# A change to a kernel

A Trainium2 kernel in raw Bass. Each change is traced through the code before it is run; then its result is given, and at the end why.

## The inputs

From the reference program:

~~~python
kernel_name = 'mk_conv_seq_d4_conv_nchw192_c4b22f'
~~~

The reference program's inputs, by name, type and shape:

~~~text
x: float32 [8, 192, 64, 64]
L0_conv_ln_g: float32 [192]
L0_conv_ln_b: float32 [192]
L0_conv_p1_w: float32 [192, 192]
L0_conv_p1_b: float32 [192]
L0_conv_p2in_w: float32 [192, 192]
L0_conv_p2in_b: float32 [192]
L0_conv_dw_w: float32 [192, 1, 3, 3]
L0_conv_dw_b: float32 [192]
L0_conv_x_proj_w: float32 [4, 44, 192]
L0_conv_dt_proj_w: float32 [4, 192, 12]
L0_conv_dt_proj_b: float32 [4, 192]
L0_conv_A_log: float32 [4, 192, 16]
L0_conv_Dp: float32 [4, 192]
L0_conv_on_g: float32 [192]
L0_conv_on_b: float32 [192]
L0_conv_ca_w1: float32 [12, 192]
L0_conv_ca_b1: float32 [12]
L0_conv_ca_w2: float32 [192, 12]
L0_conv_ca_b2: float32 [192]
L1_conv_norm_w: float32 [192]
L1_conv_norm_b: float32 [192]
L1_conv_w_in: float32 [384, 192]
L1_conv_ssm_in_w: float32 [384, 192]
L1_conv_x_proj_w: float32 [4, 28, 192]
L1_conv_dt_w: float32 [4, 192, 12]
L1_conv_dt_b: float32 [4, 192]
L1_conv_A_logs: float32 [768, 8]
L1_conv_Ds: float32 [768]
L1_conv_out_norm_w: float32 [192]
L1_conv_out_norm_b: float32 [192]
L1_conv_ssm_out_w: float32 [192, 192]
L1_conv_w_out: float32 [192, 192]
L2_conv_x_proj_weight: float32 [4, 38, 192]
L2_conv_dt_projs_weight: float32 [4, 192, 6]
L2_conv_dt_projs_bias: float32 [4, 192]
L2_conv_A_logs: float32 [768, 16]
L2_conv_Ds: float32 [768]
L2_conv_ln_g: float32 [1, 192, 1, 1]
L2_conv_ln_b: float32 [1, 192, 1, 1]
L3_conv_w1: float32 [64, 192]
L3_conv_b1: float32 [64]
L3_conv_w2: float32 [64, 64]
L3_conv_b2: float32 [64]
L3_conv_w3: float32 [192, 192]
L3_conv_b3: float32 [192]
L3_conv_wpos: float32 [64, 1, 3, 3]
L3_conv_bpos: float32 [64]
L3_conv_wse1: float32 [4, 64]
L3_conv_wse2: float32 [64, 4]
~~~

## The kernel

This version passes the check below. Parts that the changes do not touch are left out, as marked.

~~~python
# ... lines 1 to 5 stand in the diff
ALU = mybir.AluOpType
ACT = mybir.ActivationFunctionType
AX = mybir.AxisListType
F32 = mybir.dt.float32
BF16 = mybir.dt.bfloat16
NIMG, C, H, W = 8, 192, 64, 64
L = H * W
HC = C // 2
T = 512
NCH = L // T
ROWS = T // W
K = 4
NS = 16
CG = 128 // NS
NG = C // CG
NGH = NG // 2
NQ = C // 32
# ... lines 23 to 25 left out
CB = 64
WINS = ((4, 16, 16), (8, 8, 8), (12, 5, 9))
# ... lines 28 to 34 left out
PRE_W, PRE_N = columns([("p1", 2 * C), ("p2", 2 * C), ("g", 2), ("b", 2), ("p1b", 2), ("p2b", 2),
                        ("dw", 18), ("dwb", 2), ("D", 2 * K), ("mean", HC)])
SCAN_W, SCAN_N = columns([("wb", 2 * K * 128), ("wc", 2 * K * 128), ("dtb", 2 * K)])
RANK_N = 2 * K * C
L1_W, L1_N = columns([("win", 2 * C), ("ssmin", 4 * C), ("wx2", 2 * C), ("xb", 2 * 32), ("xc", 2 * 32),
                      ("xd", 2 * K * DTR1), ("dtb", 2 * K), ("D", 2 * K), ("g", 2), ("b", 2),
                      ("og", 2), ("ob", 2), ("so", 2 * C), ("wo", 2 * C), ("mean", HC),
                      ("l0g", 2), ("l0b", 2), ("ca1", 2 * 12)])
# ... lines 43 to 51 stand in the diff
    def __init__(self, arena):
        self.arena, self.at = arena, 0
    def take(self, partitions, n):
        a = self.arena[0:partitions, self.at:self.at + n]
        self.at += n
        assert self.at <= self.arena.shape[1], self.at
        return a
# ... lines 59 to 62 left out
def top_half(ap):
    if len(ap.shape) == 2:
        return ap.bitcast(BF16).rearrange("p (t two) -> p t two", two=2)[:, :, 1]
    return ap.bitcast(BF16).rearrange("p h (t two) -> p h t two", two=2)[:, :, :, 1]
def conv192(pe, ps, banks, w, x, first=True, last=True):
    for j, bank in enumerate(banks):
        for h in range(2):
            m = pe.matmul(ps[0:HC, bank, :], w[:, h, j * HC:(j + 1) * HC], x[:, h, :],
                          start=first and h == 0, stop=last and h == 1)
    return m
LN_SEMS = "ln_mean ln_centered ln_square ln_var ln_std ln_rstd ln_normed ln_out"
# ... lines 74 to 81 left out
def ln_dve(v, S, i, ps, x, xc, rstd, gain):
    v.wait_ge(S.ln_mean, i + 1)
    for h in range(2):
        m = v.tensor_tensor(xc[:, h, :], x[:, h, :], ps[0:HC, 0, :], ALU.subtract)
# ... lines 86 to 89 left out
    for h in range(2):
        m = v.scalar_tensor_tensor(xc[:, h, :], xc[:, h, :], gain[:, h:h + 1], rstd, ALU.mult, ALU.mult)
    m.then_inc(S.ln_normed, 1)
def ln_act(act, S, i, ps, xc, sq, rstd, eps, bias, out):
    act.wait_ge(S.ln_centered, i + 1)
    act.activation(sq, xc, ACT.Square).then_inc(S.ln_square, 1)
# ... lines 96 to 98 left out
    for h in range(2):
        m = act.activation(out[:, h, :], xc[:, h, :], ACT.Identity, bias=bias[:, h:h + 1])
    m.then_inc(S.ln_out, 1)
def layer0_before(nc, t, b):
    cv = Carver(t.arena)
    wt = cv.take(HC, PRE_N)
    w = {n: wt[:, a:e] for n, (a, e) in PRE_W.items()}
# ... lines 106 to 108 left out
    xc, sq, xn, gate = (halves(cv.take(HC, 2 * T), T) for _ in range(4))
    rstd = cv.take(HC, T)
    dsum = cv.take(HC, 2)
    x, xs, ps = halves(t.ys[0:HC, :], L), halves(t.xs[0:HC, :], L), t.ps
    with ExitStack() as stack:
        S = semaphores(nc, stack, LN_SEMS + " weights image cleared gate_conv branch_conv gate_done gate_stored "
                       "branch_padded taps_summed silu_done dsum_done init_done")
# ... lines 116 to 123 stand in the diff
                sp.wait_ge(S.gate_stored, 16 * NCH)
            @block.gpsimd
            def _(pool):
                nc.gpsimd.memset(pad, 0.0).then_inc(S.cleared, 1)
            @block.tensor
            def _(pe):
                pe.wait_ge(S.weights, 16)
                pe.wait_ge(S.image, 16)
# ... lines 132 to 140 left out
            def _(act):
                act.wait_ge(S.cleared, 1)
                with act.Fori(0, NCH) as i:
                    act.wait_ge(S.branch_conv, i)
                    ln_act(act, S, i, ps, xc, sq, rstd, t.eps, w["b"], xn)
# ... lines 146 to 156 left out
                for h in range(2):
                    act.wait_ge(S.taps_summed, 9 * (h + 1))
                    act.activation(xs[:, h, :], xs[:, h, :], ACT.Silu, bias=w["dwb"][:, h:h + 1])\
                       .then_inc(S.silu_done, 1)
            @block.vector
            def _(v):
                v.wait_ge(S.weights, 16)
                v.wait_ge(S.image, 16)
                v.tensor_reduce(dsum, w["D"].rearrange("p (h k) -> p h k", h=2), AX.X, ALU.add).then_inc(S.dsum_done, 1)
                with v.Fori(0, NCH) as i:
                    v.wait_ge(S.ln_out, i)
                    ln_dve(v, S, i, ps, chunk(x, i), xc, rstd, w["g"])
                v.wait_ge(S.branch_padded, NCH)
                for h in range(2):
                    acc = xs[:, h, :].rearrange("p (y x) -> p y x", x=W)
                    for k in range(9):
                        tap = pad[:, h, k // 3:k // 3 + H, k % 3:k % 3 + W]
                        if k:
                            v.wait_ge(S.taps_summed, 9 * h + k)
                            v.scalar_tensor_tensor(acc, tap, taps[:, h, k:k + 1], acc, ALU.mult, ALU.add)\
                             .then_inc(S.taps_summed, 1)
                        else:
                            v.tensor_scalar(acc, tap, taps[:, h, 0:1], None, ALU.mult).then_inc(S.taps_summed, 1)
                v.wait_ge(S.dsum_done, 1)
                for h in range(2):
                    v.wait_ge(S.silu_done, h + 1)
                    v.tensor_scalar(x[:, h, :], xs[:, h, :], dsum[:, h:h + 1], None, ALU.mult).then_inc(S.init_done, 1)
        end_phase(nc, S)
def as_rows(ap2):
    return ap2.rearrange("p (y x) -> p y x", x=W)
def scan_layer(nc, t, rank, w_scan, w_rank, w_alog, cols):
    NSTEP = K * NCH
    cv = Carver(t.arena)
    wt = cv.take(HC, SCAN_N)
    wb, wc = (wt[:, slice(*SCAN_W[n])].rearrange("p (k h m) -> p k h m", k=K, h=2) for n in ("wb", "wc"))
    dtb = wt[:, slice(*SCAN_W["dtb"])].rearrange("p (h k) -> p h k", h=2)
    wz = cv.take(HC, 2 * K * C).rearrange("p (k h o) -> p k h o", k=K, h=2)
    neg_a = cv.take(128, K * NG)
# ... lines 195 to 201 stand in the diff
    ranks = ranks.rearrange("p (w k c) -> p w k c", w=2, k=K)
    xs, ys, ps = halves(t.xs[0:HC, :], L), halves(t.ys[0:HC, :], L), t.ps
    dt, dt1, dt2 = (parts[:, 0, r] for r in range(3))
    dx, dx1, dx2 = (parts[:, 1, r] for r in range(3))
    e_buf, log_buf, relu_buf, poly_buf = dx1, dt, dt2, dx2
    DBANK, XBANK, YBANK, PBANK = 0, 2, 4, 6
# ... lines 208 to 211 left out
    def flip(ap, k):
        return ap if k < 2 else ap[:, ::-1]
    def px(ap2, k, i):
        lines = ap2.rearrange("p (y x) -> p x y", x=W) if cols[k] else as_rows(ap2)
        return lines[:, bass.ds(i * ROWS, ROWS), :]
    def shape(ap2):
        return as_rows(ap2)
    with ExitStack() as stack:
        S = semaphores(nc, stack, "weights a_exp a_ready wz_made wz_ready z_ready b_made c_made absz expz logz sqz reluz "
                       "poly big logs dt_made dx_made dt_r1 dx_r1 dt_r2 dx_r2 b_ready c_ready "
                       "dt_spread dx_spread decay u_made h_made hc_made summed y_added")
        stacked = [stack.enter_context(nc.semaphore(f"stacked{q}")) for q in range(NQ)]
# ... lines 224 to 241 left out
        with nc.Block() as block:
            @block.sync
            def _(sp):
                sp.dma_start(wt, w_scan).then_inc(S.weights, 16)
                sp.dma_start(ranks, w_rank.rearrange("p (w k c) -> p w k c", w=2, k=K)).then_inc(S.weights, 16)
                sp.dma_start(neg_a, w_alog).then_inc(S.weights, 16)
                def stack_parts(s):
                    sp.wait_ge(S.dt_r2, s + 1)
# ... lines 250 to 255 stand in the diff
                                         parts[32 * j:32 * j + 32, :, r, h, :]).then_inc(stacked[q], 16)
                def first_stacks():
                    sp.wait_ge(S.dt_r2, 1)
                    sp.wait_ge(S.dx_r2, 1)
                    for q in range(NQ):
                        h, j = q // 3, q % 3
                        for r in range(3):
                            sp.dma_start(stacks[32 * r:32 * r + 32, :, q, :],
                                         parts[32 * j:32 * j + 32, :, r, h, :]).then_inc(stacked[q], 16)
                run(sp, lambda k, i, s, prev, nxt: nxt and stack_parts(s + 1), first_stacks, lambda: None)
            @block.tensor
            def _(pe):
                pe.wait_ge(S.weights, 48)
# ... lines 269 to 276 left out
                def prepare_z(k, i, s):
                    pe.wait_ge(S.b_ready, s)
                    pe.wait_ge(S.c_ready, s)
                    for o in range(2):
                        for h in range(2):
                            m = pe.matmul(shape(ps[0:HC, PBANK + o, :]), wz[:, k, h, o * HC:(o + 1) * HC],
                                          px(xs[:, h, :], k, i), start=h == 0, stop=h == 1)
                    m.then_inc(S.z_ready, 1)
                def prepare_bc(k, i, s):
                    pe.wait_ge(S.absz, s + 1)
                    pe.wait_ge(S.reluz, s + 1)
                    for n, (wm, made) in enumerate(((wb, S.b_made), (wc, S.c_made))):
                        for h in range(2):
# ... lines 290 to 303 stand in the diff
                    pe.wait_ge(sem, s * NG + (g - ahead + 1))
                def sum_states(s, g):
                    half, n = g // NGH, g % NGH
                    if n == 0:
                        pe.wait_ge(S.y_added, 2 * s + half - 1) if not (isinstance(s, int) and 2 * s + half < 2) else None
                    pe.wait_ge(S.hc_made, s * NG + g + 1)
                    off = (NGH - 1 - n) * CG
# ... lines 311 to 318 stand in the diff
                            sum_states(s - 1, NG + g - LAG)
                        if nxt and g == 5:
                            prepare_z(*nxt, s + 1)
                        if nxt and g == 11:
                            prepare_bc(*nxt, s + 1)
# ... lines 324 to 326 left out
                def tail():
                    for g in range(NG - LAG, NG):
# ... lines 329 to 331 left out
            def _(act):
                act.wait_ge(S.weights, 48)
# ... lines 334 to 338 left out
                def softplus(k, s):
                    act.wait_ge(S.z_ready, s + 1)
                    if not isinstance(s, int) or s:
                        for q in range(NQ):
                            act.wait_ge(stacked[q], 48 * s)
# ... lines 344 to 354 left out
                def copy_b(s):
                    act.wait_ge(S.b_made, s + 1)
                    if not isinstance(s, int) or s:
                        act.wait_ge(S.u_made, s * NG)
                    act.activation(b_rep, ps[:, PBANK, :], ACT.Copy).then_inc(S.b_ready, 1)
                def copy_c(s):
                    act.wait_ge(S.c_made, s + 1)
                    if not isinstance(s, int) or s:
                        act.wait_ge(S.hc_made, s * NG)
                    act.activation(c_rep, ps[:, PBANK + 1, :], ACT.Copy).then_inc(S.c_ready, 1)
                def body(k, i, s, prev, nxt):
                    for g in range(NG):
                        if g == 1:
                            copy_c(s)
                        act.wait_ge(S.dt_spread, s * NG + g + 1)
                        bank = ps[:, DBANK + g % 2, :]
                        act.activation(bank, bank, ACT.Exp, scale=neg_a[:, k * NG + g:k * NG + g + 1])\
# ... lines 372 to 380 left out
            @block.vector
            def _(v):
                v.wait_ge(S.a_exp, 1)
                v.tensor_scalar(neg_a, neg_a, -1.0, None, ALU.mult).then_inc(S.a_ready, 1)
                def make_u(s, g):
# ... lines 386 to 392 stand in the diff
                    if not isinstance(s, int) or s:
                        v.wait_ge(S.hc_made, (s - 1) * NG + g + 1)
# ... lines 395 to 401 stand in the diff
                    v.wait_ge(S.logz, s + 1)
                    v.scalar_tensor_tensor(log_buf, e_buf, SMALL, log_buf, ALU.is_ge, ALU.mult).then_inc(S.big, 1)
                    v.wait_ge(S.big, s + 1)
                    v.wait_ge(S.poly, s + 1)
                    v.tensor_tensor(dt, log_buf, poly_buf, ALU.max).then_inc(S.logs, 1)
                def split(s, v0, v1, v2, made, r1, r2):
                    v.wait_ge(made, s + 1)
                    v.tensor_tensor(v1, v0, top_half(v0), ALU.subtract).then_inc(r1, 1)
                    v.wait_ge(r1, s + 1)
                    v.tensor_tensor(v2, v1, top_half(v1), ALU.subtract).then_inc(r2, 1)
                def add_y(pk, pi, s, half):
                    v.wait_ge(S.summed, s * NG + NGH * (half + 1))
                    dst = px(ys[:, half, :], pk, pi)
                    v.tensor_tensor(dst, dst, shape(ps[0:HC, YBANK + half, :]), ALU.add).then_inc(S.y_added, 1)
                def body(k, i, s, prev, nxt):
                    make_u(s, 0)
                    for g in range(NG):
                        if g + 1 < NG:
# ... lines 420 to 427 left out
                        if nxt and g == 14:
                            split(s + 1, dt, dt1, dt2, S.dt_made, S.dt_r1, S.dt_r2)
                        if nxt and g == 17:
                            split(s + 1, dx, dx1, dx2, S.dx_made, S.dx_r1, S.dx_r2)
                def warm():
                    logs(0)
                    split(0, dt, dt1, dt2, S.dt_made, S.dt_r1, S.dt_r2)
                    split(0, dx, dx1, dx2, S.dx_made, S.dx_r1, S.dx_r2)
                run(v, body, warm, lambda: add_y(*place(NSTEP - 1), NSTEP - 1, 1))
            @block.gpsimd
            def _(pool):
                def combine(k, i, s):
# ... lines 440 to 445 left out
                    for h in range(2):
                        m = pool.tensor_tensor(shape(dx[:, h, :]), shape(dt[:, h, :]), px(xs[:, h, :], k, i), ALU.mult)
                    m.then_inc(S.dx_made, 1)
                def body(k, i, s, prev, nxt):
                    for g in range(NG):
                        if g == 0:
                            pool.wait_ge(S.c_ready, s + 1)
                        pool.wait_ge(S.h_made, s * NG + g + 1)
                        if not (isinstance(s, int) and s == 0 and g < 3):
                            pool.wait_ge(S.summed, s * NG + (g - 2))
                        pool.tensor_tensor(hc[:, g % 3, :], hs[:, g, :], c_rep, ALU.mult).then_inc(S.hc_made, 1)
# ... lines 457 to 459 left out
        for q in range(NQ):
            nc.gpsimd.sem_clear(stacked[q])
        end_phase(nc, S)
def layer0_after(nc, t, b):
    cv = Carver(t.arena)
    wt = cv.take(HC, L1_N)
    w = {n: wt[:, a:e] for n, (a, e) in L1_W.items()}
    ca1 = w["ca1"].rearrange("p (h m) -> p h m", h=2)
    ca2 = cv.take(12, C)
    cab = cv.take(HC, 3)
    xc, sq, yn, gate = (halves(cv.take(HC, 2 * T), T) for _ in range(4))
    rstd = cv.take(HC, T)
    mean, hid, att = cv.take(HC, 2), cv.take(12, 1), cv.take(HC, 2)
    xs, ys, ps = halves(t.xs[0:HC, :], L), halves(t.ys[0:HC, :], L), t.ps
    with ExitStack() as stack:
        S = semaphores(nc, stack, LN_SEMS + " weights gate_loaded image gated mean_done hid_made hid_done att_made att_done added")
# ... lines 476 to 485 stand in the diff
            @block.tensor
            def _(pe):
                pe.wait_ge(S.weights, 48)
                with pe.Fori(0, NCH) as i:
                    pe.wait_ge(S.ln_rstd, i)
# ... lines 491 to 496 left out
                for h in range(2):
                    m = pe.matmul(ps[0:HC, 3 + h, 0:1], ca2[:, h * HC:(h + 1) * HC], hid, start=True, stop=True)
                m.then_inc(S.att_made, 1)
            @block.scalar
            def _(act):
                act.wait_ge(S.weights, 48)
                with act.Fori(0, NCH) as i:
                    act.wait_ge(S.gated, i)
                    ln_act(act, S, i, ps, xc, sq, rstd, t.eps, w["l0b"], yn)
                act.wait_ge(S.hid_made, 1)
                act.activation(hid, ps[0:12, 2, 0:1], ACT.Relu, bias=cab[0:12, 2:3], scale=1.0 / L).then_inc(S.hid_done, 1)
                act.wait_ge(S.att_made, 1)
                for h in range(2):
                    act.activation(att[:, h:h + 1], ps[0:HC, 3 + h, 0:1], ACT.Sigmoid, bias=cab[:, h:h + 1])\
                       .then_inc(S.att_done, 1)
            @block.vector
            def _(v):
                v.wait_ge(S.weights, 48)
                with v.Fori(0, NCH) as i:
                    v.wait_ge(S.ln_out, i)
                    ln_dve(v, S, i, ps, chunk(ys, i), xc, rstd, w["l0g"])
                    v.wait_ge(S.ln_out, i + 1)
                    v.wait_ge(S.gate_loaded, 16 * (i + 1))
                    v.tensor_tensor(chunk(ys, i), yn, gate, ALU.mult).then_inc(S.gated, 1)
                v.wait_ge(S.gated, NCH)
                v.tensor_reduce(mean, ys, AX.X, ALU.add).then_inc(S.mean_done, 1)
                v.wait_ge(S.image, 16)
                for h in range(2):
                    v.wait_ge(S.att_done, h + 1)
                    v.scalar_tensor_tensor(xs[:, h, :], ys[:, h, :], att[:, h:h + 1], xs[:, h, :], ALU.mult, ALU.add)\
                     .then_inc(S.added, 1)
        end_phase(nc, S)
def layer1(nc, t):
    cv = Carver(t.arena)
    wt = cv.take(HC, L1_N)
    w = {n: wt[:, a:e] for n, (a, e) in L1_W.items()}
    half2 = lambda n: w[n].rearrange("p (h o) -> p h o", h=2)
    win, ssmin, wx2, so, wo = (half2(n) for n in ("win", "ssmin", "wx2", "so", "wo"))
    xb, xcw, xd, dtb, dd = (half2(n) for n in ("xb", "xc", "xd", "dtb", "D"))
    dtw = cv.take(K * DTR1, K * C).rearrange("p (k c) -> p k c", k=K)
    pick = cv.take(K * DS1, K * HC).rearrange("p (k c) -> p k c", k=K)
    wu = cv.take(HC, 4 * C).rearrange("p (h o) -> p h o", h=2)
    xc, sq, xn, xss, z, sx2, ez, rz, gain, term = (halves(cv.take(HC, 2 * T), T) for _ in range(10))
    rstd = cv.take(HC, T)
    dsum, dsum2 = cv.take(HC, 2), cv.take(HC, 2)
    ddp = cv.take(HC, 2 * K)
    rows_b, bc, rows_dt = cv.take(K * DS1, T), cv.take(K * DS1, T), cv.take(K * DTR1, T)
    xs, ys, ps = halves(t.xs[0:HC, :], L), halves(t.ys[0:HC, :], L), t.ps
    pair = lambda n: ps[0:HC, n:n + 2, :]
    with ExitStack() as stack:
        S = semaphores(nc, stack, LN_SEMS + " weights wu_made wu_ready u_made x2_made xss_done z_done sx2_done rows_made "
# ... lines 548 to 561 stand in the diff
                for h in range(2):
                    for m in range(2):
                        mm = pe.matmul(ps[0:HC, h, 0:2 * C], win[:, m, h * HC:(h + 1) * HC], ssmin[:, m, :],
                                       start=m == 0, stop=m == 1)
                    mm.then_inc(S.wu_made, 1)
                pe.wait_ge(S.wu_ready, 2)
                with pe.Fori(0, NCH) as i:
                    pe.wait_ge(S.bc_done, i)
                    pe.wait_ge(S.term_done, 2 * K * i)
                    pe.wait_ge(M.ln_rstd, i)
                    ln_pe(pe, S, i, ps, w["mean"], chunk(xs, i), sq)
# ... lines 573 to 581 left out
                    m.then_inc(S.u_made, 1)
# ... lines 583 to 585 left out
                    for bank, wm, rows in ((0, xb, K * DS1), (1, xcw, K * DS1), (2, xd, K * DTR1)):
                        for h in range(2):
                            m = pe.matmul(ps[0:rows, bank, :], wm[:, h, :], xss[:, h, :], start=h == 0, stop=h == 1)
                        if bank:
                            m.then_inc(S.rows_made if bank == 1 else S.dt_rows_made, 1)
                    pe.wait_ge(S.bc_done, i + 1)
                    pe.wait_ge(S.dt_copied, i + 1)
                    for k in range(K):
                        bank = 4 + 2 * (k % 2)
# ... lines 595 to 599 left out
                        for h in range(2):
                            m = pe.matmul(ps[0:HC, bank + h, :], dtw[:, k, h * HC:(h + 1) * HC], rows_dt,
                                          start=True, stop=True)
                        m.then_inc(S.dt_z, 1)
                        pe.matmul(ps[0:HC, k % 2, :], pick[:, k, :], bc, start=True, stop=True).then_inc(S.bc_spread, 1)
                    pe.wait_ge(S.y_done, i + 1)
                    ln_pe(pe, M, i, ps, w["mean"], gain, sq)
                    pe.wait_ge(S.yz_done, i + 1)
                    conv192(pe, ps, (2, 3), so, xc).then_inc(S.out_made, 1)
# ... lines 609 to 611 left out
            def _(act):
                act.wait_ge(S.weights, 64)
# ... lines 614 to 616 left out
                with act.Fori(0, NCH) as i:
                    act.wait_ge(S.x2_made, i)
                    ln_act(act, S, i, ps, xc, sq, rstd, t.eps, w["b"], xn)
                    act.wait_ge(S.u_made, i + 1)
# ... lines 621 to 629 left out
                    for k in range(K):
                        n = K * i + k
                        bank = 4 + 2 * (k % 2)
                        act.wait_ge(S.dt_z, n + 1)
                        act.wait_ge(S.dt_done, n)
                        for h in range(2):
                            m = act.activation(ez[:, h, :], ps[0:HC, bank + h, :], ACT.Abs, bias=dtb[:, h, k:k + 1])
                        m.then_inc(S.abs_done, 1)
                        for h in range(2):
                            m = act.activation(rz[:, h, :], ps[0:HC, bank + h, :], ACT.Relu, bias=dtb[:, h, k:k + 1])
# ... lines 640 to 644 left out
                    ln_act(act, M, i, ps, xc, sq, rstd, t.eps, w["ob"], xc)
            @block.vector
            def _(v):
                v.wait_ge(S.weights, 64)
                v.tensor_reduce(dsum, dd, AX.X, ALU.add).then_inc(S.dsum_done, 1)
                v.tensor_reduce(dsum2, ddp.rearrange("p (h k) -> p h k", h=2), AX.X, ALU.add).then_inc(S.dsum2_done, 1)
                v.wait_ge(S.dsum_done, 1)
                v.wait_ge(S.dsum2_done, 1)
                with v.Fori(0, NCH) as i:
                    v.wait_ge(S.out_made, i)
                    ln_dve(v, S, i, ps, chunk(xs, i), xc, rstd, w["g"])
                    v.wait_ge(S.b_copied, i + 1)
                    v.wait_ge(S.bc_spread, K * i)
                    v.tensor_tensor(bc, rows_b, ps[0:K * DS1, 1, :], ALU.mult).then_inc(S.bc_done, 1)
                    for k in range(K):
# ... lines 660 to 669 left out
                        for h in range(2):
                            v.tensor_tensor(out[:, h, :], out[:, h, :], ps[0:HC, k % 2, :], ALU.mult)\
# ... lines 672 to 676 left out
                    for h in range(2):
                        m = v.scalar_tensor_tensor(gain[:, h, :], gain[:, h, :], dsum[:, h:h + 1], xss[:, h, :],
                                                   ALU.add, ALU.mult)
                    m.then_inc(S.y_done, 1)
                    ln_dve(v, M, i, ps, gain, xc, rstd, w["og"])
                    v.wait_ge(M.ln_out, i + 1)
                    v.tensor_tensor(xc, xc, z, ALU.mult).then_inc(S.yz_done, 1)
                    v.wait_ge(S.out_made, i + 1)
                    v.wait_ge(S.yz_done, i + 1)
                    v.tensor_tensor(z, pair(2), sx2, ALU.mult).then_inc(S.s_done, 1)
                    v.wait_ge(S.o_made, i + 1)
                    v.tensor_tensor(chunk(xs, i), chunk(xs, i), pair(4), ALU.add).then_inc(S.x_done, 1)
                v.wait_ge(S.x_done, NCH)
                for h in range(2):
                    v.tensor_scalar(ys[:, h, :], xs[:, h, :], dsum2[:, h:h + 1], None, ALU.mult).then_inc(S.init_done, 1)
        end_phase(nc, S)
def layer3_first(nc, t):
    cv = Carver(t.arena)
    xc64 = cv.take(CB, L)
    wt, wt2 = cv.take(HC, L3_N), cv.take(128, L3B_N)
    w = {n: wt[:, a:e] for n, (a, e) in L3_W.items()}
    w1 = w["w1"].rearrange("p (h o) -> p h o", h=2)
    b1 = wt2[0:CB, slice(*L3B_W["b1"])]
    xc, sq = (halves(cv.take(HC, 2 * T), T) for _ in range(2))
    rstd = cv.take(HC, T)
    ys, ps = halves(t.ys[0:HC, :], L), t.ps
    with ExitStack() as stack:
        S = semaphores(nc, stack, LN_SEMS + " weights conv_made conv_done")
# ... lines 705 to 712 stand in the diff
                with pe.Fori(0, NCH) as i:
                    pe.wait_ge(S.ln_rstd, i)
                    ln_pe(pe, S, i, ps, w["mean"], chunk(ys, i), sq)
                    pe.wait_ge(S.ln_out, i + 1)
                    pe.wait_ge(S.conv_done, i)
                    for h in range(2):
# ... lines 719 to 721 left out
            def _(act):
                act.wait_ge(S.weights, 32)
                with act.Fori(0, NCH) as i:
                    ln_act(act, S, i, ps, xc, sq, rstd, t.eps, w["b"], chunk(ys, i))
# ... lines 726 to 729 left out
            def _(v):
                v.wait_ge(S.weights, 32)
                with v.Fori(0, NCH) as i:
                    v.wait_ge(S.ln_out, i)
                    ln_dve(v, S, i, ps, chunk(ys, i), xc, rstd, w["g"])
        end_phase(nc, S)
def layer3_windows(nc, t, n_win):
    nw, step, k = WINS[n_win]
    kk, nn = k * k, nw * nw
    P2 = nn // 2
    KP = k + 2
    LU, LP = P2 * kk, P2 * KP * KP
    cv = Carver(t.arena)
    xc = cv.take(CB, L)
    fold12 = cv.take(CB, L)
    at = cv.at
    unf = cv.take(CB, kk * nn).rearrange("p (a b m n) -> p a b m n", a=k, b=k, m=nw)
    cv.at = at
    pad = cv.take(128, LP)
    acc = cv.take(128, LP)
    cv.at = at + 17424
    uc = cv.take(128, LU)
    wt2 = cv.take(128, L3B_N)
    se2 = cv.take(8, 128)
    icnt = xc if nw == 12 else None
    ysum, hid, att = cv.take(128, P2), cv.take(8, P2), cv.take(128, P2)
    w = {n: wt2[:, a:e] for n, (a, e) in L3B_W.items()}
    out = (t.xs[0:CB, 0:L], t.xs[0:CB, L:2 * L], fold12)[n_win]
# ... lines 758 to 761 left out
    ps = t.ps
    total = CB * kk * nn
    flat = t.fold_scratch[0:total]
    as_unf = flat.rearrange("(c j) -> c j", c=CB)
    as_patch = flat.rearrange("(a n c r) -> a c n r", a=2, c=CB, r=kk)
    flat2 = t.fold_scratch2[0:total]
    as_unf2 = flat2.rearrange("(c j) -> c j", c=CB)
# ... lines 769 to 789 stand in the diff
                    sp.dma_start(uc3[a * CB:(a + 1) * CB], as_patch[a]).then_inc(S.patches, 16)
                sp.wait_ge(S.joined, 1)
                for a in range(2):
                    sp.dma_start(as_patch2[a], uc3[a * CB:(a + 1) * CB]).then_inc(S.stored2, 16)
                sp.wait_ge(S.stored2, 32)
# ... lines 795 to 797 left out
            def _(pool):
                for a in range(k):
                    src = as_rows(xc)[:, a:a + step * (nw - 1) + 1:step, :]
                    for c in range(k):
                        m = pool.tensor_copy(unf[:, a, c], src[:, :, c:c + step * (nw - 1) + 1:step])
# ... lines 803 to 809 left out
            def _(pe):
                pe.wait_ge(S.weights, 32)
# ... lines 812 to 819 left out
                pe.matmul(ps[:, 5, 0:P2], se2, hid, start=True, stop=True).then_inc(S.att_made, 1)
# ... lines 821 to 831 left out
            def _(v):
                v.wait_ge(S.weights, 32)
                v.wait_ge(S.padded, 1)
                lo, n = KP + 1, LP - 2 * KP - 2
                for j in range(9):
                    off = lo + (j // 3 - 1) * KP + j % 3 - 1
                    src, dst, tap = pad[:, off:off + n], acc[:, lo:lo + n], w["dw"][:, j:j + 1]
                    if j == 0:
                        v.tensor_scalar(dst, src, tap, w["dwb"], ALU.mult, ALU.add).then_inc(S.taps, 1)
                    else:
                        v.wait_ge(S.taps, j)
                        v.scalar_tensor_tensor(dst, src, tap, dst, ALU.mult, ALU.add).then_inc(S.taps, 1)
# ... lines 844 to 846 left out
                v.tensor_tensor(uc3, uc3, att.unsqueeze(2).broadcast_to([128, P2, kk]), ALU.mult).then_inc(S.scaled, 1)
# ... lines 848 to 851 left out
                img = as_rows(out)
                done = 0
                if step == k:
# ... lines 855 to 857 left out
                else:
                    v.memset(out, 0.0).then_inc(S.folded, 1)
                    done = 1
                    for a in range(k):
                        for c0, c1 in ((0, step), (step, k)):
                            dst = img[:, a:a + step * (nw - 1) + 1:step, c0 // step * step:]
                            x0 = c0 // step * step
                            rows = img[:, a:a + step * (nw - 1) + 1:step, x0:x0 + step * nw] if x0 + step * nw <= W else None
                            if rows is not None:
                                dst = rows.rearrange("p m (n c) -> p m n c", c=step)[:, :, :, 0:c1 - c0]
                                src = unf[:, a, c0:c1].rearrange("p c m n -> p m n c")
                                v.wait_ge(S.folded, done)
                                v.tensor_tensor(dst, dst, src, ALU.add).then_inc(S.folded, 1)
                                done += 1
                            else:
                                dst = img[:, a:a + step * (nw - 1) + 1:step, x0:x0 + step * (nw - 1)]
                                dst = dst.rearrange("p m (n c) -> p m n c", c=step)[:, :, :, 0:c1 - c0]
                                src = unf[:, a, c0:c1, :, 0:nw - 1].rearrange("p c m n -> p m n c")
                                v.wait_ge(S.folded, done)
                                v.tensor_tensor(dst, dst, src, ALU.add).then_inc(S.folded, 1)
                                x1 = x0 + step * (nw - 1)
                                dst = img[:, a:a + step * (nw - 1) + 1:step, x1:x1 + c1 - c0]
                                src = unf[:, a, c0:c1, :, nw - 1].rearrange("p c m -> p m c")
                                v.wait_ge(S.folded, done + 1)
                                v.tensor_tensor(dst, dst, src, ALU.add).then_inc(S.folded, 1)
                                done += 2
                    v.wait_ge(S.counts, 16)
                    v.wait_ge(S.folded, done)
                    v.tensor_tensor(out, out, icnt, ALU.mult).then_inc(S.folded, 1)
        end_phase(nc, S)
def layer3_last(nc, t, b):
    cv = Carver(t.arena)
    cv.take(CB, L)
    fold12 = cv.take(CB, L)
    wt, wt2 = cv.take(HC, L3_N), cv.take(128, L3B_N)
    w3x = wt[:, slice(*L3_W["w3x"])].rearrange("p (h o) -> p h o", h=2)
    b3 = wt[:, slice(*L3_W["b3"])]
    w3c = wt2[0:CB, slice(*L3B_W["w3c"])].rearrange("p (n o) -> p n o", n=3)
    res = cv.take(HC, 4 * T).rearrange("p (h n t) -> p h n t", h=2, n=2)
    ys, ps = halves(t.ys[0:HC, :], L), t.ps
    folds = (t.xs[0:CB, 0:L], t.xs[0:CB, L:2 * L], fold12)
    out = t.out[b].rearrange("(h p) l -> p h l", h=2)
    with ExitStack() as stack:
        S = semaphores(nc, stack, "weights made0 made1 biased0 biased1 stored0 stored1")
        made, biased, stored = (S.made0, S.made1), (S.biased0, S.biased1), (S.stored0, S.stored1)
# ... lines 903 to 910 stand in the diff
                        sp.dma_start(out[:, :, bass.ds((2 * i + n) * T, T)], res[:, :, n, :]).then_inc(stored[n], 16)
                for n in range(2):
                    sp.wait_ge(stored[n], 16 * (NCH // 2))
            @block.tensor
            def _(pe):
                pe.wait_ge(S.weights, 32)
                with pe.Fori(0, NCH // 2) as i:
                    for n in range(2):
                        at = bass.ds((2 * i + n) * T, T)
                        pe.wait_ge(biased[n], i)
                        for o in range(2):
                            bank = ps[0:HC, 2 * n + o, :]
                            cut = slice(o * HC, (o + 1) * HC)
                            for h in range(2):
                                pe.matmul(bank, w3x[:, h, cut], ys[:, h, at], start=h == 0, stop=False)
                            for f in range(3):
                                m = pe.matmul(bank, w3c[:, f, cut], folds[f][:, at], start=False, stop=f == 2)
                        m.then_inc(made[n], 1)
            @block.scalar
            def _(act):
                with act.Fori(0, NCH // 2) as i:
                    for n in range(2):
                        act.wait_ge(made[n], i + 1)
                        act.wait_ge(stored[n], 16 * i)
                        for o in range(2):
# ... lines 936 to 951 stand in the diff
        t.fold_scratch2 = nc.dram_tensor("fold_scratch2", (CB * 81 * 144,), F32).ap()
        t.sel, t.gather = sel, gather
        t.eps = sb("eps", [128, 1], F32)
        S = semaphores(nc, stack, "constants eps_set")
        with nc.Block() as block:
            @block.gpsimd
            def _(pool):
# ... lines 959 to 973 stand in the diff
            layer3_last(nc, t, b)
def by_half(w):
    w = np.asarray(w)
    return np.ascontiguousarray(w.reshape(2, HC, -1).transpose(1, 0, 2)).reshape(HC, -1)
def host_layouts(a):
    a = {k: np.asarray(v) for k, v in a.items()}
    f = np.float32
    mean = np.full((HC, HC), 1.0 / C, f)
    d = {"x_in": a["x"].reshape(NIMG, C, L)}
    def put(name, spec, parts):
        assert [n for n, _ in spec.items()] == list(parts), name
        d[name] = np.concatenate([p.reshape(p.shape[0], -1) for p in parts.values()], axis=1)
        assert all(p.size // p.shape[0] == spec[n][1] - spec[n][0] for n, p in parts.items())
    put("pre_w", PRE_W, {
# ... lines 988 to 992 left out
    for s, xp, dp, db, al, rank in (("s0", "L0_conv_x_proj_w", "L0_conv_dt_proj_w", "L0_conv_dt_proj_b", "L0_conv_A_log", 12),
# ... lines 994 to 1001 left out
        d[s + "_r"] = np.stack([w[:, :rank].transpose(1, 0, 2), a[dp].transpose(2, 0, 1)], axis=1).reshape(rank, -1)
        al = a[al].reshape(K, NG, CG * NS)
# ... lines 1004 to 1007 left out
    put("l1_w", L1_W, {
        "win": by_half(win[:C]), "ssmin": by_half(a["L1_conv_ssm_in_w"].T), "wx2": by_half(win[C:].T),
        "xb": rows(xp[:, DTR1:DTR1 + DS1]), "xc": rows(xp[:, DTR1 + DS1:]), "xd": rows(xp[:, :DTR1]),
# ... lines 1011 to 1015 left out
    dtw = np.zeros((K, DTR1, K, C), f)
    pick = np.zeros((K, DS1, K, HC), f)
    for k in range(K):
        dtw[k, :, k] = a["L1_conv_dt_w"][k].T
        pick[k, :, k] = 1.0
    d["l1_dtw"], d["pick"] = dtw.reshape(K * DTR1, -1), pick.reshape(K * DS1, -1)
    d["l2_d"] = by_half(a["L2_conv_Ds"].reshape(K, C).T)
    d["ca2"] = np.ascontiguousarray(a["L0_conv_ca_w2"].T)
    cab = np.zeros((HC, 3), f)
    cab[:, 0:2] = by_half(a["L0_conv_ca_b2"])
    cab[0:12, 2] = a["L0_conv_ca_b1"]
    d["cab"] = cab
    w3 = a["L3_conv_w3"]
    put("l3_w", L3_W, {"w1": by_half(np.concatenate([a["L3_conv_w1"].T] * 2, axis=1)), "w3x": by_half(w3.T), "b3": by_half(a["L3_conv_b3"]),
# ... lines 1030 to 1032 left out
    se2 = np.zeros((2, 4, 2, CB), f)
    for h in range(2):
        w2[h, :, h] = a["L3_conv_w2"].T
        se1[h, :, h] = a["L3_conv_wse1"].T
        se2[h, :, h] = a["L3_conv_wse2"].T
    two = lambda v: np.concatenate([v.reshape(CB, -1)] * 2, axis=0)
    put("l3b_w", L3B_W, {"w2": w2.reshape(128, 128), "se1": se1.reshape(128, 8), "b2": two(a["L3_conv_b2"]),
# ... lines 1040 to 1042 left out
    d["se2"] = se2.reshape(8, 128)
    bf = mybir.dt.np(BF16)
    sel = np.zeros((3, 4, CG, 4, CG, NS), f)
    for g in range(4):
        for c in range(CG):
            sel[:, g, c, g, c] = 1.0
    d["sel_c"] = sel.reshape(HC, 4, 128).astype(bf)
    gather = np.zeros((CG, NS, (2 * NGH - 1) * CG), f)
    for c in range(CG):
        gather[c, :, (NGH - 1) * CG + c] = 1.0
    d["gather_c"] = gather.reshape(128, -1)
    nw, step, k = WINS[2]
    n = np.zeros(H, f)
    for m in range(nw):
        n[m * step:m * step + k] += 1.0
    d["inv_count"] = np.broadcast_to((1.0 / np.outer(n, n)).reshape(1, L), (CB, L)).astype(f)
    return {n: np.ascontiguousarray(v) for n, v in d.items()}
def kernel(**inputs):
    import concourse.bacc as bacc
    from concourse.bass_utils import run_bass_kernel_spmd
    nc = bacc.Bacc("TRN2", target_bir_lowering=False, num_devices=1)
    arrays = host_layouts(inputs)
    aps = {n: nc.dram_tensor(n, v.shape, mybir.dt.from_np(v.dtype), kind="ExternalInput").ap()
           for n, v in arrays.items()}
    out = nc.dram_tensor("out", (NIMG, C, L), F32, kind="ExternalOutput").ap()
    build(nc, aps, out)
    r = run_bass_kernel_spmd(nc, [arrays], core_ids=[0])
    return r.results[0]["out"].reshape(NIMG, C, H, W)
~~~

## The check

Each version is built for the chip and then run in the instruction-level simulator with its race detector on. The run must end, and the outputs must be finite and agree with the reference within bounds. A version can fail by a data race, a semaphore race, a deadlock, NaN or inf, wrong values, a read of memory that it has not written, or a refusal by the build. The simulator fills memory that was never written with NaN and refuses most reads of bytes that still belong to an earlier tile.

## Change 1, to the kernel above

~~~diff
--- before.py
+++ after.py
@@ -1,5 +1,5 @@
+from collections import namedtuple
 from contextlib import ExitStack
-from types import SimpleNamespace
 import numpy as np
 import concourse.bass as bass
 from concourse import mybir
@@ -43,9 +43,10 @@
 L3_W, L3_N = columns([("w1", 2 * 2 * CB), ("w3x", 2 * C), ("b3", 2), ("g", 2), ("b", 2), ("mean", HC)])
 L3B_W, L3B_N = columns([("w2", 128), ("se1", 8), ("b2", 1), ("dw", 9), ("dwb", 1), ("w3c", 3 * C), ("b1", 1)])
 def semaphores(nc, stack, names):
-    return SimpleNamespace(**{n: stack.enter_context(nc.semaphore(n)) for n in names.split()})
+    names = names.split()
+    return namedtuple("Semaphores", names)(*[stack.enter_context(nc.semaphore(n)) for n in names])
 def end_phase(nc, sems):
-    for s in vars(sems).values():
+    for s in sems:
         nc.gpsimd.sem_clear(s)
     nc.all_engine_barrier()
 class Carver:
@@ -116,8 +117,8 @@
         with nc.Block() as block:
             @block.sync
             def _(sp):
-                sp.dma_start(wt, t.pre_w).then_inc(S.weights, 16)
-                sp.dma_start(x, t.x_in[b].rearrange("(h p) l -> p h l", h=2)).then_inc(S.image, 16)
+                sp.dma_start(wt, t.inp["pre_w"]).then_inc(S.weights, 16)
+                sp.dma_start(x, t.inp["x_in"][b].rearrange("(h p) l -> p h l", h=2)).then_inc(S.image, 16)
                 with sp.Fori(0, NCH) as i:
                     sp.wait_ge(S.gate_done, i + 1)
                     sp.dma_start(t.gate_scratch[:, :, bass.ds(i * T, T)], gate).then_inc(S.gate_stored, 16)
@@ -195,7 +196,7 @@
     hs = cv.take(128, NG * T).rearrange("p (g t) -> p g t", g=NG)
     parts = cv.take(HC, 2 * 3 * 2 * T).rearrange("p (q r h t) -> p q r h t", q=2, r=3, h=2)
     stacks = cv.take(HC, 2 * NQ * T).rearrange("p (q n t) -> p q n t", q=2, n=NQ)
-    u = cv.take(128, 2 * T).rearrange("p (n t) -> p n t", n=2)
+    u = cv.take(128, 3 * T).rearrange("p (n t) -> p n t", n=3)
     hc = cv.take(128, 3 * T).rearrange("p (n t) -> p n t", n=3)
     b_rep, c_rep = cv.take(128, T), cv.take(128, T)
     ranks = hs[0:rank, 0:6, :].rearrange("p g t -> p (g t)")[:, 0:RANK_N]
@@ -250,6 +251,7 @@
                     sp.wait_ge(S.dx_r2, s + 1)
                     for q in range(NQ):
                         h, j = q // 3, q % 3
+                        sp.wait_ge(S.dt_spread, s * NG + 4 * (q + 1) - NG)
                         sp.wait_ge(S.dx_spread, s * NG + 4 * (q + 1) - NG)
                         for r in range(3):
                             sp.dma_start(stacks[32 * r:32 * r + 32, :, q, :],
@@ -290,14 +292,16 @@
                             m = pe.matmul(shape(ps[:, PBANK + n, :]), wm[:, k, h, :], px(xs[:, h, :], k, i),
                                           start=h == 0, stop=h == 1)
                         m.then_inc(made, 1)
-                def spread(s, g):
-                    q, part = g // 4, g % 4
-                    if part == 0:
-                        pe.wait_ge(stacked[q], 48 * (s + 1))
-                    for n, bank, free, done in ((0, DBANK, S.h_made, S.dt_spread), (1, XBANK, S.u_made, S.dx_spread)):
-                        wait_used(free, s, g, 2)
-                        pe.matmul(ps[:, bank + g % 2, :], t.sel[:, part, :], top_half(stacks[:, n, q, :]),
-                                  start=True, stop=True).then_inc(done, 1)
+                def spread_dt(s, g):
+                    wait_used(S.h_made, s, g, 2)
+                    pe.matmul(ps[:, DBANK + g % 2, :], t.sel[:, g % 4, :], top_half(stacks[:, 0, g // 4, :]),
+                              start=True, stop=True).then_inc(S.dt_spread, 1)
+                def spread_dx(s, g):
+                    if g % 4 == 0:
+                        pe.wait_ge(stacked[g // 4], 48 * (s + 1))
+                    wait_used(S.u_made, s, g, 2)
+                    pe.matmul(ps[:, XBANK + g % 2, :], t.sel[:, g % 4, :], top_half(stacks[:, 1, g // 4, :]),
+                              start=True, stop=True).then_inc(S.dx_spread, 1)
                 def wait_used(sem, s, g, ahead):
                     if isinstance(s, int) and s * NG + g < ahead:
                         return
@@ -311,8 +315,11 @@
                     pe.matmul(ps[0:HC, YBANK + half, :], t.gather[:, off:off + HC], hc[:, g % 3, :],
                               start=n == 0, stop=n == NGH - 1).then_inc(S.summed, 1)
                 def body(k, i, s, prev, nxt):
+                    spread_dx(s, 0)
                     for g in range(NG):
-                        spread(s, g)
+                        spread_dt(s, g)
+                        if g + 1 < NG:
+                            spread_dx(s, g + 1)
                         if g >= LAG:
                             sum_states(s, g - LAG)
                         elif prev:
@@ -386,7 +393,9 @@
                     v.wait_ge(S.dx_spread, s * NG + g + 1)
                     if g == 0:
                         v.wait_ge(S.b_ready, s + 1)
-                    v.tensor_tensor(u[:, g % 2, :], ps[:, XBANK + g % 2, :], b_rep, ALU.mult).then_inc(S.u_made, 1)
+                    if not isinstance(s, int) or s or g >= 3:
+                        v.wait_ge(S.h_made, s * NG + g - 2)
+                    v.tensor_tensor(u[:, g % 3, :], ps[:, XBANK + g % 2, :], b_rep, ALU.mult).then_inc(S.u_made, 1)
                 def make_h(k, i, s, g):
                     v.wait_ge(S.decay, s * NG + g + 1)
                     v.wait_ge(S.u_made, s * NG + g + 1)
@@ -395,7 +404,7 @@
                         v.wait_ge(S.h_made, (s - 1) * NG + g + 1)
                     first = isinstance(s, int) and s % NCH == 0
                     last = T - 1 if k < 2 else 0
-                    v.tensor_tensor_scan(flip(hs[:, g, :], k), flip(ps[:, DBANK + g % 2, :], k), flip(u[:, g % 2, :], k),
+                    v.tensor_tensor_scan(flip(hs[:, g, :], k), flip(ps[:, DBANK + g % 2, :], k), flip(u[:, g % 3, :], k),
                                          0.0 if first else hs[:, g, last:last + 1], ALU.mult, ALU.add)\
                      .then_inc(S.h_made, 1)
                 def logs(s):
@@ -476,10 +485,10 @@
         with nc.Block() as block:
             @block.sync
             def _(sp):
-                sp.dma_start(wt, t.l1_w).then_inc(S.weights, 16)
-                sp.dma_start(ca2, t.ca2).then_inc(S.weights, 16)
-                sp.dma_start(cab, t.cab).then_inc(S.weights, 16)
-                sp.dma_start(xs, t.x_in[b].rearrange("(h p) l -> p h l", h=2)).then_inc(S.image, 16)
+                sp.dma_start(wt, t.inp["l1_w"]).then_inc(S.weights, 16)
+                sp.dma_start(ca2, t.inp["ca2"]).then_inc(S.weights, 16)
+                sp.dma_start(cab, t.inp["cab"]).then_inc(S.weights, 16)
+                sp.dma_start(xs, t.inp["x_in"][b].rearrange("(h p) l -> p h l", h=2)).then_inc(S.image, 16)
                 with sp.Fori(0, NCH) as i:
                     sp.wait_ge(S.gated, i)
                     sp.dma_start(gate, t.gate_scratch[:, :, bass.ds(i * T, T)]).then_inc(S.gate_loaded, 16)
@@ -548,14 +557,15 @@
                        "dt_rows_made b_copied dt_copied bc_done dt_z bc_spread abs_done exp_done ln_done relu_done dt_done "
                        "term_done gain_done y_done yz_done out_made s_done o_made x_done dsum_done dsum2_done init_done "
                        "m_mean m_centered m_square m_var m_std m_rstd m_normed m_out")
-        M = SimpleNamespace(**{"ln_" + n[2:]: s for n, s in vars(S).items() if n.startswith("m_")})
+        M = namedtuple("Norm", LN_SEMS.split())(S.m_mean, S.m_centered, S.m_square, S.m_var, S.m_std, S.m_rstd,
+                                                S.m_normed, S.m_out)
         with nc.Block() as block:
             @block.sync
             def _(sp):
-                sp.dma_start(wt, t.l1_w).then_inc(S.weights, 16)
-                sp.dma_start(dtw, t.l1_dtw.rearrange("p (k c) -> p k c", k=K)).then_inc(S.weights, 16)
-                sp.dma_start(pick, t.pick.rearrange("p (k c) -> p k c", k=K)).then_inc(S.weights, 16)
-                sp.dma_start(ddp, t.l2_d).then_inc(S.weights, 16)
+                sp.dma_start(wt, t.inp["l1_w"]).then_inc(S.weights, 16)
+                sp.dma_start(dtw, t.inp["l1_dtw"].rearrange("p (k c) -> p k c", k=K)).then_inc(S.weights, 16)
+                sp.dma_start(pick, t.inp["pick"].rearrange("p (k c) -> p k c", k=K)).then_inc(S.weights, 16)
+                sp.dma_start(ddp, t.inp["l2_d"]).then_inc(S.weights, 16)
             @block.tensor
             def _(pe):
                 pe.wait_ge(S.weights, 64)
@@ -705,8 +715,8 @@
         with nc.Block() as block:
             @block.sync
             def _(sp):
-                sp.dma_start(wt, t.l3_w).then_inc(S.weights, 16)
-                sp.dma_start(wt2, t.l3b_w).then_inc(S.weights, 16)
+                sp.dma_start(wt, t.inp["l3_w"]).then_inc(S.weights, 16)
+                sp.dma_start(wt2, t.inp["l3b_w"]).then_inc(S.weights, 16)
             @block.tensor
             def _(pe):
                 pe.wait_ge(S.weights, 32)
@@ -769,21 +779,17 @@
     as_patch2 = flat2.rearrange("(a n c r) -> a c n r", a=2, c=CB, r=kk)
     unf2 = unf.rearrange("p a b m n -> p (a b m n)")
     spans = [(a, min(a + T, LU)) for a in range(0, LU, T)]
-    def windows(a, lo, hi):
-        im = as_rows(xc)
-        e = lambda n: step * (nw - 1) + n + 1
-        return im, e
     with ExitStack() as stack:
         S = semaphores(nc, stack, "weights counts unfolded stored patches cleared padded conv_made conv_done summed hid_made hid_done "
                        "att_made att_done scaled taps joined stored2 unf_loaded folded")
         with nc.Block() as block:
             @block.sync
             def _(sp):
-                sp.dma_start(wt2, t.l3b_w).then_inc(S.weights, 16)
-                sp.dma_start(se2, t.se2).then_inc(S.weights, 16)
+                sp.dma_start(wt2, t.inp["l3b_w"]).then_inc(S.weights, 16)
+                sp.dma_start(se2, t.inp["se2"]).then_inc(S.weights, 16)
                 sp.wait_ge(S.unfolded, k)
                 if icnt is not None:
-                    sp.dma_start(icnt, t.inv_count).then_inc(S.counts, 16)
+                    sp.dma_start(icnt, t.inp["inv_count"]).then_inc(S.counts, 16)
                 sp.dma_start(as_unf, unf2).then_inc(S.stored, 16)
                 sp.wait_ge(S.stored, 16)
                 for a in range(2):
@@ -903,8 +909,8 @@
         with nc.Block() as block:
             @block.sync
             def _(sp):
-                sp.dma_start(wt, t.l3_w).then_inc(S.weights, 16)
-                sp.dma_start(wt2, t.l3b_w).then_inc(S.weights, 16)
+                sp.dma_start(wt, t.inp["l3_w"]).then_inc(S.weights, 16)
+                sp.dma_start(wt2, t.inp["l3b_w"]).then_inc(S.weights, 16)
                 with sp.Fori(0, NCH // 2) as i:
                     for n in range(2):
                         sp.wait_ge(biased[n], i + 1)
@@ -936,16 +942,18 @@
                             m = act.activation(res[:, o, n, :], ps[0:HC, 2 * n + o, :], ACT.Identity, bias=b3[:, o:o + 1])
                         m.then_inc(biased[n], 1)
         end_phase(nc, S)
-def build(nc, d, out, phases=99):
-    t = SimpleNamespace(**d)
-    t.out = out
+class Tensors:
+    pass
+def build(nc, d, out):
+    t = Tensors()
+    t.inp, t.out = d, out
     with ExitStack() as stack:
         sb = lambda n, s, dt: stack.enter_context(nc.sbuf_tensor(n, s, dt))
         t.xs = sb("xs", [128, 2 * L], F32)
         t.ys = sb("ys", [128, 2 * L], F32)
         sel = sb("sel", [HC, 4, 128], BF16)
         gather = sb("gather", [128, (2 * NGH - 1) * CG], F32)
-        t.arena = sb("arena", [128, 35500], F32)
+        t.arena = sb("arena", [128, 36000], F32)
         t.ps = stack.enter_context(nc.psum_tensor("ps", [128, 8, T], F32))
         t.gate_scratch = nc.dram_tensor("gate_scratch", (HC, 2, L), F32).ap()
         t.fold_scratch = nc.dram_tensor("fold_scratch", (CB * 81 * 144,), F32).ap()
@@ -959,15 +967,15 @@
                 pool.memset(t.eps[:, :], EPS).then_inc(S.eps_set, 1)
             @block.sync
             def _(sp):
-                sp.dma_start(sel[:, :, :], t.sel_c).then_inc(S.constants, 16)
-                sp.dma_start(gather[:, :], t.gather_c).then_inc(S.constants, 16)
+                sp.dma_start(sel[:, :, :], t.inp["sel_c"]).then_inc(S.constants, 16)
+                sp.dma_start(gather[:, :], t.inp["gather_c"]).then_inc(S.constants, 16)
                 sp.wait_ge(S.constants, 32)
         with nc.Fori(0, NIMG) as b:
             layer0_before(nc, t, b)
-            scan_layer(nc, t, 12, t.s0_w, t.s0_r, t.s0_a, (True, False, True, False))
+            scan_layer(nc, t, 12, t.inp["s0_w"], t.inp["s0_r"], t.inp["s0_a"], (True, False, True, False))
             layer0_after(nc, t, b)
             layer1(nc, t)
-            scan_layer(nc, t, 6, t.s2_w, t.s2_r, t.s2_a, (False, True, False, True))
+            scan_layer(nc, t, 6, t.inp["s2_w"], t.inp["s2_r"], t.inp["s2_a"], (False, True, False, True))
             layer3_first(nc, t)
             for n in range(3):
                 layer3_windows(nc, t, n)
~~~

### Trace

1. Hunks in order.
- Imports, `semaphores`, `end_phase`: `namedtuple` replaces `SimpleNamespace`; the clear loop runs over the tuple.
- DMA sources in every phase: `t.name` becomes `t.inp["name"]`.
- `u` grows from 2 to 3 slots of T.
- `stack_parts`: new wait on `dt_spread`.
- `spread` splits into `spread_dt` (banks 0, 1) and `spread_dx` (banks 2, 3); the `stacked` wait lives in `spread_dx` only.
- PE `body`: `spread_dx` runs one group ahead.
- `make_u`: slot `g % 3`, new wait on `h_made`; `make_h` reads slot `g % 3`.
- `M` is built from `LN_SEMS`.
- The helper `windows` is removed.
- `build`: class `Tensors`, `phases` gone, arena 35500 to 36000.

2. Constants. NS = 16, CG = 8, NG = 24, NGH = 12, NQ = 6, NCH = 8, T = 512, NSTEP = 32. Each stack q serves groups 4q to 4q+3.

3. Does the scan phase fit the arena? `take` asserts `self.at <= self.arena.shape[1]`. Takes in fp32 words:
- `wt`: SCAN_N = 1024 + 1024 + 8 = 2056
- `wz`: 2·4·192 = 1536
- `neg_a`: 96
- `hs`: 24·512 = 12288
- `parts`: 12·512 = 6144
- `stacks`: 12·512 = 6144
- `u`: 1536
- `hc`: 1536
- `b_rep`, `c_rep`: 1024

Sum: 2056 + 1536 + 96 = 3688; 15976; 22120; 28264; 29800; 31336; 32360. That is below 36000, and below 35500 too. Lines 208 to 211 are left out; the printed takes leave 3640 words spare.

4. Does the larger arena fit SBUF? Bytes per partition, old version:
- `xs` 8192·4 = 32768
- `ys` 32768
- `sel` 4·128·2 = 1024
- `gather` 23·8·4 = 736
- `arena` 35500·4 = 142000
- `eps` 4

Total 209300. New arena: 36000·4 = 144000, total 211300. The Trainium skill, page "SBUF — State Buffer", gives 224 KiB active per partition less a 16 KiB descriptor scratch, about 208 KiB: 229376 − 16384 = 212992 bytes. About 212,800 − 211,300: about 1,500 bytes remain. Rounding each of six tensors up to 128 bytes would cost under 300 bytes. The page marks the 208 KiB as approximate, so the margin is thin, yet the printed numbers fit.

5. Renames. Names passed to `namedtuple` must be identifiers, distinct, no keyword, no leading underscore. The printed lists (`weights`, `big`, `logs`, `counts`, `stored2`, `made0`) satisfy that; none is `count` or `index`. The text of `LN_SEMS` is ln_mean, ln_centered, ln_square, ln_var, ln_std, ln_rstd, ln_normed, ln_out; `M` receives m_mean, m_centered, m_square, m_var, m_std, m_rstd, m_normed, m_out, the same order. Every key used (among them `pre_w`, `l1_w`, `ca2`, `cab`, `l1_dtw`, `pick`, `l2_d`, `se2`, `inv_count`, `sel_c`, `gather_c`, `s0_r`) is the former attribute name of a `d` entry. Remaining `t.sel`, `t.gather`, `t.ps`, `t.eps`, `t.out` and the scratch tensors are assigned in `build`. `kernel` calls `build(nc, aps, out)` with three arguments. No printed line calls `windows`; it held no wait.

6. Does `spread_dt` read a stack before it lands? PE order in step s: dx0, dt0, dx1, dt1, dx2, ..., dt22, dx23, dt23. `spread_dx(s, g)` with `g % 4 == 0` runs `pe.wait_ge(stacked[g // 4], 48 * (s + 1))`. dx0 precedes dt0; dx4 is issued in trip g = 3, ahead of dt4; dx20 in trip 19, ahead of dt20. Each DMA writes `stacks[32r:32r+32, :, q, :]`, both n = 0 and n = 1, three DMAs of 16 give 48 per step. The wait blocks the PE stream before both readers of stack q. Closed.

7. Is a stack overwritten while still read? `stack_parts(s + 1)` called in step s waits for `(s+1)·24 + 4(q+1) − 24 = 24s + 4(q+1)` on both counters. For s = 0, q = 0: 4, so dt0..dt3 and dx0..dx3 are complete. For q = 5: 24, the whole step. For s = 30, q = 5: 744 = 31·24. dt3 now follows dx3, so the `dx_spread` wait alone no longer covers it; the added `dt_spread` wait does. Each counter has a single incrementing engine, 24 per step as before.

8. PSUM banks. `wait_used` waits for `s·24 + g − 1`.
- dt(g) writes bank g % 2 after `h_made ≥ 24s + g − 1`, which means make_h(g − 2), last reader of that bank, is done. s = 0, g = 0, 1: skipped. s = 1, g = 0: 23, make_h(0, 22), bank 0. Make_h itself waited on `decay`, so the in-place Exp is also behind.
- dx(g) writes bank 2 + g % 2 after `u_made ≥ 24s + g − 1`, make_u(g − 2). s = 0, g = 2: 1. s = 31, g = 23: 766, make_u(31, 21), bank 3.

While DVE reads bank 2 for make_u(0), PE writes bank 3 or banks 0, 1. No bank is shared unordered.

9. Slots of `u`. 24 mod 3 = 0, so slot `g % 3` continues across steps. make_u(s, g) overwrites what make_h of three groups back read. New wait: `h_made ≥ 24s + g − 2`. s = 0, g = 3: 1, make_h(0, 0), slot 0. s = 1, g = 0: 22, make_h(0, 21), slot 0. s = 31, g = 23: 765, make_h(31, 20), slot 2. For s = 0, g < 3 as an integer the wait is skipped and the slots are fresh. The test `isinstance(s, int) and s % NCH == 0` shows the first chunk of a direction carries an integer s; `run` (lines 224 to 241) is left out. make_h reads after `u_made ≥ 24s + g + 1`, so the slot is written first.

10. Deadlock? DVE begins `make_u(s, 0)` and then, under `if g + 1 < NG:`, lines 420 to 427 are left out; the printed shape and the old 2 slots allow one group of lookahead: u0, u1, h0, u2, h1.
- The new DVE wait names make_h(g − 3), issued earlier on DVE itself.
- dx(g + 1) needs make_u(g − 1), which needs dx(g − 1): earlier.
- make_u(g + 1) needs dx(g + 1), issued directly behind dt(g); dt(g) needs make_h(g − 2), earlier on DVE than make_u(g + 1).
- dx(g + 1) now precedes `sum_states(s, g − LAG)` and the prepare calls of trip g. At step start nothing moves: dx0 and dt0 swap only, both behind `stacked[0]`.
- dx1 needs `u_made ≥ 24s`, from the prior step. dx2, in trip 1, needs make_u(s, 0), which needs `b_ready ≥ s + 1`; `copy_b` needs `b_made` (trip 11 of step s − 1) and `u_made ≥ 24s`. The call site of `copy_b` is left out; ACT's trip g = 0 needs only dt0, which precedes dx2.
- The `stacked[q]` wait arrives one trip earlier. Its DMAs need `dt_r2`, `dx_r2` ≥ s + 1 (trips 14 and 17 of step s − 1) and spreads of step s − 1. Nothing from step s is required.
- `add_y` on DVE needs `summed`; dx(g + 1) ahead of a sum needs only make_u(g − 1). make_u(g − 1) is issued before make_h(g − 2), which dt(g) already required. So the moved dx adds no new blocking.

No cycle appears.

11. Semaphore values. `softplus` waits `stacked[q] ≥ 48s`, full multiples, unchanged. `end_phase` clears every member of S, including the m_ names, then the barrier.

12. Weighing. No printed line shows a race, a cycle or a wrong index. The riskiest new access is `spread_dt` reading `stacks` without its own wait, closed by `pe.wait_ge(stacked[g // 4], 48 * (s + 1))` in the preceding `spread_dx`, with the overwrite closed by the `dt_spread` wait. The residual risk is the SBUF margin of about 1,500 bytes, which would show as a build refusal. The forecast is a pass.

Verdict before the run: it passes the check (chance of passing: 80 in 100).

### Result

The version passed the check.

## Why change 1 passed

A near version failed with a data race:

~~~text
RaceCondition: Single-core race (core 0)
WRITE(arena) without proper synchronization with prior op READ(arena) which is DVE instruction #71, but this WRITE is only synchronized with DVE instructions through #69.
Prior Instruction I-4290 : DVE TensorScalarPtr wait:S[u_made]>=1 out=[dt.float32@arena_set+3688:[[35500, 128], [1, 512]]] in=[dt.float32@ps_set:[[4096, 128], [1, 512]], 0, dt.float32@arena_set+28264:[[35500, 128], [1, 512]]] op0=AluOpType.mult reverse0=False op1=AluOpType.add reverse1=False apply_transpose=False is_tensor_scalar_addr=False is_scalar_tensor_tensor=True is_tensor_tensor_scan=True negate_second_output=False  update:S[h_made]++1
[cut]
~~~

From that version to this one:

~~~diff
--- before.py
+++ after.py
@@ -197,5 +197,5 @@
     parts = cv.take(HC, 2 * 3 * 2 * T).rearrange("p (q r h t) -> p q r h t", q=2, r=3, h=2)
     stacks = cv.take(HC, 2 * NQ * T).rearrange("p (q n t) -> p q n t", q=2, n=NQ)
-    u = cv.take(128, 2 * T).rearrange("p (n t) -> p n t", n=2)
+    u = cv.take(128, 3 * T).rearrange("p (n t) -> p n t", n=3)
     hc = cv.take(128, 3 * T).rearrange("p (n t) -> p n t", n=3)
     b_rep, c_rep = cv.take(128, T), cv.take(128, T)
@@ -394,5 +394,7 @@
                     if g == 0:
                         v.wait_ge(S.b_ready, s + 1)
-                    v.tensor_tensor(u[:, g % 2, :], ps[:, XBANK + g % 2, :], b_rep, ALU.mult).then_inc(S.u_made, 1)
+                    if not isinstance(s, int) or s or g >= 3:
+                        v.wait_ge(S.h_made, s * NG + g - 2)
+                    v.tensor_tensor(u[:, g % 3, :], ps[:, XBANK + g % 2, :], b_rep, ALU.mult).then_inc(S.u_made, 1)
                 def make_h(k, i, s, g):
                     v.wait_ge(S.decay, s * NG + g + 1)
@@ -403,5 +405,5 @@
                     first = isinstance(s, int) and s % NCH == 0
                     last = T - 1 if k < 2 else 0
-                    v.tensor_tensor_scan(flip(hs[:, g, :], k), flip(ps[:, DBANK + g % 2, :], k), flip(u[:, g % 2, :], k),
+                    v.tensor_tensor_scan(flip(hs[:, g, :], k), flip(ps[:, DBANK + g % 2, :], k), flip(u[:, g % 3, :], k),
                                          0.0 if first else hs[:, g, last:last + 1], ALU.mult, ALU.add)\
                      .then_inc(S.h_made, 1)
@@ -952,5 +954,5 @@
         sel = sb("sel", [HC, 4, 128], BF16)
         gather = sb("gather", [128, (2 * NGH - 1) * CG], F32)
-        t.arena = sb("arena", [128, 35500], F32)
+        t.arena = sb("arena", [128, 36000], F32)
         t.ps = stack.enter_context(nc.psum_tensor("ps", [128, 8, T], F32))
         t.gate_scratch = nc.dram_tensor("gate_scratch", (HC, 2, L), F32).ap()
~~~

The exposed place is the reuse of `u` on VectorE. In the old `spread`, the dx matmul of group g followed the dt wait `wait_used(free, s, g, 2)` on `h_made`. So `dx_spread` implied that make_h(g − 2), the previous reader of slot `g % 2`, had finished. Now `spread_dx(s, g + 1)` follows only `spread_dt(s, g)`, so make_u(g) inherits order up to make_h(g − 3).

With two slots that is one group short, and the near version's message shows it. The prior read is the scan writing `arena_set+3688` (`hs`, group 0) and reading `arena_set+28264`, slot 0 of `u` by the sum of the takes. The write is cut from the message; among the printed lines only `make_u` writes `u`, and with two slots its next write to slot 0 is make_u(0, 2).

The rule comes from the message: between two VectorE compute instructions, a write must be synchronized with the earlier one's read of those bytes, even on the same engine. The Trainium skill, "VectorE: DVE Perf Modes", measures only read-after-write there.

With `u[:, g % 3, :]` the previous reader is make_h(g − 3), and `v.wait_ge(S.h_made, s * NG + g - 2)` waits for exactly it: value 1 at s = 0, g = 3. `spread_dt(s, g − 1)` waits for the same value, so the third slot likely suffices alone (not run). The simulator pass settles nothing about the chip.

The trace in hindsight. Step 9 decided it; its values 1, 22 and 765 recount correctly. It never noted that the reordering removed the order protecting two slots. Step 12 named `spread_dt` reading `stacks` as riskiest, while the near version failed on `u`.

Step 10 says "At step start nothing moves: dx0 and dt0 swap only". In trip 0, `spread_dx(s, 1)` also moves ahead of `sum_states(s - 1, NG + g - LAG)`. Its last bullet says make_u(g − 1) is issued before make_h(g − 2); on the trace's own order that fails at g = 1, where `make_u(s, 0)` opens the body of step s after make_h(s − 1, 23), so dx2 does put a new wait ahead of the rest of trip 1.

Step 10 rested on left-out lines for the VectorE order and the `copy_b` call site, step 9 on `run`, and step 3 on unprinted lines after the printed takes. The result settles that the larger arena fits SBUF, since the build accepted it, and shows no deadlock in the simulator.

To carry over. When a producer is moved ahead of a wait on its own engine, recount for each rotating buffer downstream which earlier reader the consumer's semaphore still implies. Compare that with the slot count, including when reader and writer share an engine.
